# A change to a kernel

A Trainium2 kernel in raw Bass. Each change is traced through the code before it is run; then its result is given, and at the end why.

## The inputs

From the reference program:

~~~python
kernel_name = 'mk_xattn_seq_d4_seqx_r2_4af5ff'
~~~

The reference program's inputs, by name, type and shape:

~~~text
x: float32 [2, 2048, 512]
ctx_2048: float32 [2, 77, 1024]
mask_S_fk1: float32 [2048]
mask_S_fk0: float32 [2048]
L0_xattn_Wq: float32 [512, 1024]
L0_xattn_Wk: float32 [1024, 1024]
L0_xattn_Wv: float32 [1024, 1024]
L0_xattn_Wo: float32 [1024, 512]
L0_xattn_bo: float32 [512]
L0_xattn_token_indices_A: int32 [2]
L0_xattn_token_indices_B: int32 [2]
L1_xattn_wq: float32 [512, 512]
L1_xattn_wk: float32 [1024, 128]
L1_xattn_wv: float32 [1024, 128]
L1_xattn_wo: float32 [512, 512]
L1_xattn_norm_w: float32 [512]
L2_xattn_Wq: float32 [512, 1024]
L2_xattn_Wk: float32 [1024, 1024]
L2_xattn_Wv: float32 [1024, 1024]
L2_xattn_Wo: float32 [1024, 512]
L2_xattn_bo: float32 [512]
L2_xattn_token_indices_A: int32 [2]
L2_xattn_token_indices_B: int32 [2]
L3_xattn_wq: float32 [512, 512]
L3_xattn_wk: float32 [1024, 128]
L3_xattn_wv: float32 [1024, 128]
L3_xattn_wo: float32 [512, 512]
L3_xattn_norm_w: float32 [512]
~~~

## The kernel

This version passes the check below. Parts that the changes do not touch are left out, as marked.

~~~python
from contextlib import ExitStack
import numpy as np
import concourse.bass as bass
from concourse import mybir
ALU = mybir.AluOpType
ACT = mybir.ActivationFunctionType
X = mybir.AxisListType.X
F32 = mybir.dt.float32
F32R = mybir.dt.float32r
I32 = mybir.dt.int32
P = 128
ROUNDS = 2
BATCH, ROWS, C = 2, 2048, 512
TOK, CTX = 77, 1024
HEADS = 16
DENSE_D, GROUP_D, KV_HEADS = 64, 32, 4
INNER = HEADS * DENSE_D
KEYS = HEADS * TOK
TILES = ROWS // P
CT, XT = C // P, CTX // P
PAIRS = INNER // P
CHUNKS = -(-KEYS // P)
BANK = 512
DUOS = TILES // 2
UNROLL = 2
TILE_LOOP = (3, TILES - 3)
ALL_DUOS = BATCH * DUOS
DUO_LOOPS = [(DUOS * b + 1, DUOS * b + DUOS - 3) for b in range(BATCH)]
# ... lines 29 to 44 left out
WINDOW_AT = [0]
for _p in range(PAIRS):
    WINDOW_AT.append(WINDOW_AT[-1] + (-(-(_p + 1) * 2 * TOK // P)) * P - window_start(_p))
def build(nc, x, ctx_t, mask_a, mask_b, d_wq_t, d_wk, d_wv, d_wo, d_bo, d_idx,
          g_wq, g_wk, g_wv, g_wo, g_norm, ident_c, half_c, quarter_c, member_c, select_c, spread_c, token_c, out):
    ctx = ExitStack()
    with ctx:
        def sem(name):
            return ctx.enter_context(nc.semaphore(name))
        def sb(name, shape, dt=F32, scope=ctx):
            return scope.enter_context(nc.sbuf_tensor(name, shape, dt))
        ident = sb("ident", [P, P])
        half = sb("half", [P, 2])
        quarter = sb("quarter", [P, 4])
# ... lines 59 to 61 left out
        norm_sb = sb("norm_sb", [P, CT])
        ctx_sb = sb("ctx_sb", [P, XT, BATCH * TOK])
        x_ring = sb("x_ring", [P, TILES, C])
        wst = [sb("wst0", [P, XT, C])]
# ... lines 66 to 72 left out
        banks = ctx.enter_context(nc.psum_tensor("banks", [P, 8, BANK], F32))
# ... lines 74 to 78 left out
        with ExitStack() as s:
            gq_hi = sb("gq_hi", [P, CT, C], F32R, s)
            gq_lo = sb("gq_lo", [P, CT, C], F32R, s)
            go_hi = sb("go_hi", [P, CT, C], F32R, s)
            go_lo = sb("go_lo", [P, CT, C], F32R, s)
            gk = sb("gk", [P, KV_HEADS, 2, BATCH, 4 * TOK], F32R, s)
# ... lines 85 to 107 left out
        with ExitStack() as s:
            xt_hi = sb("xt_hi", [P, 2, CT, P], F32R, s)
            xt_lo = sb("xt_lo", [P, 2, CT, P], F32R, s)
            pt_hi = sb("pt_hi", [P, CHUNKS, P], F32R, s)
            pt_lo = sb("pt_lo", [P, CHUNKS, P], F32R, s)
            probs = sb("probs", [P, 2, KEYS], F32, s)
            xs = sb("xs", [P, 2, C], F32, s)
        with ExitStack() as s:
            sb("before_probs", [P, 2 * 2 * CT * P + 2 * CHUNKS * P], F32, s)
            v_bd = sb("v_bd", [P, WINDOW_AT[PAIRS]], F32, s)
        with ExitStack() as s:
            gxt_hi = sb("gxt_hi", [P, CT, 2 * P], F32R, s)
            gxt_lo = sb("gxt_lo", [P, CT, 2 * P], F32R, s)
            gpt_hi = sb("gpt_hi", [P, CHUNKS, 2 * P], F32R, s)
# ... lines 122 to 128 stand in the diff
        row_max = small[:, 0:16]
        row_sum = small[:, 16:32]
        row_rcp = small[:, 32:48]
# ... lines 132 to 135 left out
        rms = small[:, 50:52]
        mean_sq = small[:, 52:54]
        exponent = small[:, 54:56]
# ... lines 139 to 145 stand in the diff
        xs_ready = sem("xs_ready")
        x_updated = sem("x_updated")
        w_in = [sem("w_in0"), sem("w_in1")]
        w_first = sem("w_first")
        gw_in = sem("gw_in")
        aux_in = sem("aux_in")
        proj_done, proj_read = sem("proj_done"), sem("proj_read")
        kbd_ready, vbd_ready, zero_done = sem("kbd_ready"), sem("vbd_ready"), sem("zero_done")
        kt_raw, kt_hi_made, kt_lo_made = sem("kt_raw"), sem("kt_hi_made"), sem("kt_lo_made")
        vt_raw, vt_hi_made, vt_lo_made = sem("vt_raw"), sem("vt_hi_made"), sem("vt_lo_made")
        bias_link = sem("bias_link")
        d_xt_raw, d_xt_hi, d_xt_lo = sem("d_xt_raw"), sem("d_xt_hi"), sem("d_xt_lo")
        d_scores, d_biased, d_max = sem("d_scores"), sem("d_biased"), sem("d_max")
        d_shifted, d_exp, d_sum, d_rcp = sem("d_shifted"), sem("d_exp"), sem("d_sum"), sem("d_rcp")
        d_probs, d_bo_added = sem("d_probs"), sem("d_bo_added")
        d_pt_raw, d_pt_hi, d_pt_lo = sem("d_pt_raw"), sem("d_pt_hi"), sem("d_pt_lo")
# ... lines 162 to 168 stand in the diff
        g_sq, g_var, g_rms, g_xn = sem("g_sq"), sem("g_var"), sem("g_rms"), sem("g_xn")
        g_xt_raw, g_xt_hi, g_xt_lo = sem("g_xt_raw"), sem("g_xt_hi"), sem("g_xt_lo")
        g_q, g_qt_hi, g_qt_lo = sem("g_q"), sem("g_qt_hi"), sem("g_qt_lo")
        g_scores, g_max, g_shifted, g_exp = sem("g_scores"), sem("g_max"), sem("g_shifted"), sem("g_exp")
        g_sum_done, g_rcp, g_probs = sem("g_sum_done"), sem("g_rcp"), sem("g_probs")
# ... lines 174 to 183 stand in the diff
            for lo, hi in loops:
                while i < lo:
                    step(i, i)
                    i += 1
                with eng.Fori(0, (hi - lo) // UNROLL) as j:
                    for u in range(UNROLL):
                        step(UNROLL * j + (lo + u), lo + u)
                i = hi
            while i <= last:
                step(i, i)
                i += 1
        def there(i, d, lo=0, n=TILES):
            return not isinstance(i, int) or lo <= i + d < n
        def o_bank(m):
            return 6 if duo(m, 0) else 0
        def duo(m, d):
            return there(m, d, 0, ALL_DUOS)
        def product(pe, dst, pairs, first=True, last=True, check=True):
            n = 3 * len(pairs)
            at = 0
            for (a_hi, a_lo), (b_hi, b_lo) in pairs:
                for a, b in ((a_hi, b_hi), (a_hi, b_lo), (a_lo, b_hi)):
                    mm = pe.matmul(dst, a, b, start=first and at == 0, stop=last and at == n - 1,
# ... lines 207 to 209 left out
        GROUPS = [(ct, h0, nh) for ct in range(CT) for h0, nh in S_BANKS]
        KT_BANKS = (0, 1, 2, 6)
# ... lines 212 to 214 left out
        def key_table_pe(pe, visit, numbers):
            for n in numbers:
                ct, h0, nh = GROUPS[n]
                if n >= len(KT_BANKS):
                    pe.wait_ge(kt_lo_made, visit * len(GROUPS) + n - len(KT_BANKS) + 1)
                for p in range(h0 // 2, (h0 + nh) // 2):
                    at = (p - h0 // 2) * 2 * TOK
                    mm = pe.matmul(banks[:, KT_BANKS[n % 4], at:at + 2 * TOK], wst[0][:, p, ct * P:(ct + 1) * P],
                                   k_bd[:, p, :], start=True, stop=True)
                mm.then_inc(kt_raw, 1)
        def value_table_pe(pe, visit, chunks):
            for c in chunks:
                if c >= len(VT_BANKS):
                    pe.wait_ge(vt_lo_made, visit * CHUNKS + c - len(VT_BANKS) + 1)
                for p in pairs_of(c):
                    at = WINDOW_AT[p] + c * P - window_start(p)
                    mm = pe.matmul(banks[0:rows_of(c), VT_BANKS[c % 3], :], v_bd[:, at:at + rows_of(c)], wst[1][:, p, :],
                                   start=p == pairs_of(c)[0], stop=p == pairs_of(c)[-1])
                mm.then_inc(vt_raw, 1)
        def group_project_k(pe, rnd):
            pe.wait_ge(gw_in, 80 * rnd + 80)
            for kt in range(XT):
                mm = pe.matmul(banks[:, 2, 0:BATCH * TOK], kv_weights(0)[:, kt, :], ctx_sb[:, kt, :], start=kt == 0, stop=kt == XT - 1)
            mm.then_inc(g_proj, 1)
# ... lines 239 to 248 stand in the diff
                pe.wait_ge(xs_ready, g0 + i + 1)
                for ct in range(CT):
                    mm = pe.transpose(banks[:, 6, ct * P:(ct + 1) * P], xs[:, u % 2, ct * P:(ct + 1) * P], ident[:, :])
                mm.then_inc(d_xt_raw, 1)
            def step(i, u):
                g = g0 + i
                if there(i, -2):
                    if isinstance(i, int) and i == 2:
                        pe.wait_ge(vt_lo_made, CHUNKS * (visit + 1))
                    pe.wait_ge(d_probs, g - 1)
                    for k, (c0, ncs) in enumerate(T_BANKS):
                        if there(i, -3):
                            pe.wait_ge(d_pt_lo, 3 * g - 8 + k)
                        for c in range(c0, c0 + ncs):
                            mm = pe.transpose(banks[0:rows_of(c), 3 + k, (c - c0) * P:(c - c0 + 1) * P],
                                              probs[:, u % 2, c * P:c * P + rows_of(c)], ident[:, :])
                        mm.then_inc(d_pt_raw, 1)
                if isinstance(i, int) and i == TILES and b < BATCH - 1:
# ... lines 267 to 269 left out
                if isinstance(i, int) and i == TILES + 1 and b < BATCH - 1:
                    key_table_pe(pe, visit + 1, range(HALF, len(GROUPS)))
                if isinstance(i, int) and i == TILES and b == BATCH - 1:
                    pe.wait_ge(d_biased, 3 * (g0 + TILES))
# ... lines 274 to 279 stand in the diff
                        if there(i, -1):
                            pe.wait_ge(d_biased, 3 * g - 2 + k)
                        cols = slice(h0 * TOK, (h0 + nh) * TOK)
                        product(pe, banks[:, k, 0:nh * TOK],
                                [((xt_hi[:, u % 2, ct, :], xt_lo[:, u % 2, ct, :]), (kt_hi[:, ct, cols], kt_lo[:, ct, cols]))
                                 for ct in range(CT)]).then_inc(d_scores, 1)
                if there(i, 1, 2):
                    turn_x(i + 1, u + 1)
                if there(i, -2):
                    if there(i, -3) or b:
                        pe.wait_ge(x_updated, a0 + i - 2)
                    for c in range(CHUNKS):
# ... lines 292 to 294 left out
                        mm = product(pe, banks[:, 7, :], [((pt_hi[0:r, c, :], pt_lo[0:r, c, :]), (vt_hi[0:r, c, :], vt_lo[0:r, c, :]))],
                                     first=c == 0, last=c == CHUNKS - 1)
# ... lines 297 to 307 left out
            turn_x(0, 0)
            value_table_pe(pe, visit, range(X_AFTER[0], X_AFTER[1]))
            pe.wait_ge(d_xt_lo, g0 + 1)
            turn_x(1, 1)
            value_table_pe(pe, visit, range(X_AFTER[1], CHUNKS))
            sweep(pe, 0, TILES + 1, [TILE_LOOP], step)
        K_BANKS = (5, 2, 3, 4)
        V_BANKS = 3
        V_LOADS = CHUNKS // 2
        def kv_weights(n):
            return wst[0][:, 2 * n:2 * n + 2, :].rearrange("p a n -> p (a n)").rearrange("p (t n) -> p t n", t=XT)
# ... lines 319 to 325 stand in the diff
            def spread_v(numbers):
# ... lines 327 to 333 stand in the diff
                        r = rows_of(c)
                        mm = pe.matmul(banks[0:r, 3 + at % V_BANKS, c % 2 * 2 * P:(c % 2 + 1) * 2 * P],
                                       select[:, c * P % TOK:c * P % TOK + r],
                                       v1[0:TOK, b, :, :].rearrange("p a n -> p (a n)"), start=True, stop=True)
                    mm.then_inc(v_spread, 1)
            def scores(m, u, side):
                d = d0 + m
                for k, (h0, nh) in enumerate(S_BANKS):
                    if side == 0 and duo(m, -1):
                        pe.wait_ge(g_shifted, 6 * d - 2 + k)
                    if side == 1:
                        pe.wait_ge(g_shifted, 6 * d + 1 + k)
                    for grp in range(h0 // 4, -(-(h0 + nh) // 4)):
# ... lines 347 to 349 left out
                        mm = product(pe, banks[:, k, (lo - h0) * TOK:(hi - h0) * TOK],
                                     [((qt_hi[:, u % 2, grp, own], qt_lo[:, u % 2, grp, own]),
                                       (gk[:, grp, 0, u // DUOS, cols], gk[:, grp, 1, u // DUOS, cols]))])
                    mm.then_inc(g_scores, 1)
            def turn_probs(t, side, before):
                pe.wait_ge(g_probs, t + 1)
                for k, (c0, ncs) in enumerate(T_BANKS):
                    if before:
                        pe.wait_ge(g_pt_lo, 3 * t - 2 + k)
                    for c in range(c0, c0 + ncs):
# ... lines 360 to 371 stand in the diff
                if isinstance(m, int) and m == 0:
                    spread_v(range(6, 9))
                if duo(m, -1):
                    turn_probs(2 * d - 1, 1, True)
                if duo(m, 1):
                    pe.wait_ge(g_xt_lo, 2 * d + 4)
                    if isinstance(m, int) and m == -1:
                        pe.wait_ge(wq_lo, CT * (rnd + 1))
                    for g in range(KV_HEADS):
                        if g % 2 == 0 and duo(m, -2):
                            pe.wait_ge(x_updated, a0 + 2 * m - 3 + g // 2)
                        mm = product(pe, banks[:, 6 + g // 2, g % 2 * 2 * P:(g % 2 + 1) * 2 * P],
                                     [((gq_hi[:, ct, g * P:(g + 1) * P], gq_lo[:, ct, g * P:(g + 1) * P]),
# ... lines 385 to 390 stand in the diff
                    spread_v(range(9, BATCH * V_LOADS))
                if duo(m, 0):
                    scores(m, u, 1)
                if duo(m, -1):
                    pe.wait_ge(g_pt_lo, 6 * d)
                    for g in range(KV_HEADS):
# ... lines 397 to 401 left out
                        mm = product(pe, banks[:, o_bank(m) + g // 2, g % 2 * 2 * P:(g % 2 + 1) * 2 * P],
# ... lines 403 to 406 left out
                        if g % 2:
                            mm.then_inc(g_o, 1)
                if isinstance(m, int) and m == 0:
# ... lines 410 to 423 stand in the diff
                    for side in range(2):
                        own = slice(side * P, (side + 1) * P)
                        if not duo(m, 0):
                            pe.wait_ge(x_updated, a0 + 2 * m - 3 + side)
                        for half_of in range(2):
                            pe.wait_ge(g_ot_lo, 2 * d - 1 + half_of)
                            mm = product(pe, banks[:, 6 + side, :], [((ot_hi[:, ct, own], ot_lo[:, ct, own]), (go_hi[:, ct, :], go_lo[:, ct, :]))
# ... lines 431 to 442 stand in the diff
            parts = [of_round(w, rnd)[:, :, q * C:(q + 1) * C] for w in (d_wk, d_wv) for q in range(2)]
            parts += [of_round(d_wq_t, rnd), of_round(d_wo, rnd)]
            act.dma_start(wst[0][:, :, 0:2 * P], parts[0][:, :, 0:2 * P]).then_inc(w_first, 16)
            act.dma_start(wst[0][:, :, 2 * P:4 * P], parts[0][:, :, 2 * P:4 * P]).then_inc(w_in[0], 16)
            act.dma_start(wst[1][:, :, :], parts[1]).then_inc(w_in[1], 16)
# ... lines 448 to 451 left out
            for n in range(4):
                for t in range(4 * n, 4 * n + 4):
                    act.wait_ge(proj_done, 16 * rnd + t + 1)
                    act.activation((k_t if t < PAIRS else v_t)[:, t % PAIRS, :], banks[:, t % 8, 0:BATCH * TOK],
                                   ACT.Copy).then_inc(proj_read, 1)
                act.dma_start(wst[n % 2][:, :, :], parts[n + 2]).then_inc(w_in[n % 2], 16)
        def key_table_act(act, visit, numbers):
            for n in numbers:
                ct, h0, nh = GROUPS[n]
# ... lines 461 to 467 stand in the diff
                act.wait_ge(d_xt_raw, g0 + i + 1)
                if there(i, -2):
                    act.wait_ge(d_scores, 3 * (g0 + i) - 3)
                act.activation(xt_hi[:, u % 2, :, :].rearrange("p t n -> p (t n)"), banks[:, 6, :],
                               ACT.Copy).then_inc(d_xt_hi, 1)
            def step(i, u):
                g = g0 + i
                if there(i, -2):
                    if there(i, -3):
                        act.wait_ge(d_out, g - 2)
                    for k, (c0, ncs) in enumerate(T_BANKS):
                        act.wait_ge(d_pt_raw, 3 * g - 5 + k)
# ... lines 480 to 485 stand in the diff
                    xt_part(i + 1, u + 1)
                if there(i, 0):
                    act.wait_ge(d_shifted, g + 1)
                    act.activation(probs[:, u % 2, :], probs[:, u % 2, :], ACT.Exp, scale=DENSE_SCALE).then_inc(d_exp, 1)
            if b == 0:
                key_table_act(act, visit, range(len(GROUPS)))
            for c in range(CHUNKS):
                if c in X_AFTER:
                    xt_part(X_AFTER.index(c), X_AFTER.index(c))
                r = rows_of(c)
                act.wait_ge(vt_raw, visit * CHUNKS + c + 1)
                act.activation(vt_hi[0:r, c, :], banks[0:r, VT_BANKS[c % 3], :], ACT.Copy).then_inc(vt_hi_made, 1)
            sweep(act, 0, TILES + 1, [TILE_LOOP], step)
        def copy_probs(act, k, bank, dst):
            c0, ncs = T_BANKS[k]
            full = ncs if rows_of(c0 + ncs - 1) == P else ncs - 1
            ins = act.activation(dst[:, c0:c0 + full, :], banks[:, bank, 0:full * P].rearrange("p (c n) -> p c n", n=P), ACT.Copy)
            if full < ncs:
                c, r = c0 + full, rows_of(c0 + full)
                ins = act.activation(dst[0:r, c, :], banks[0:r, bank, full * P:ncs * P], ACT.Copy)
            return ins
        def rest_of_probs(dve, k, bank, hi, lo):
            c0, ncs = T_BANKS[k]
            full = ncs if rows_of(c0 + ncs - 1) == P else ncs - 1
            at = slice(c0, c0 + full)
            ins = dve.tensor_tensor(lo[:, at, :], banks[:, bank, 0:full * P].rearrange("p (c n) -> p c n", n=P),
                                    hi[:, at, :].bitcast(F32), ALU.subtract)
            if full < ncs:
                c, r = c0 + full, rows_of(c0 + full)
                ins = dve.tensor_tensor(lo[0:r, c, :], banks[0:r, bank, full * P:ncs * P],
# ... lines 516 to 521 left out
        def group_act(act, rnd, x0):
            d0 = rnd * ALL_DUOS
# ... lines 524 to 530 left out
            def step(m, u):
# ... lines 532 to 558 left out
                if isinstance(m, int) and m == -3:
                    act.wait_ge(gw_in, 80 * rnd + 80)
                    for ct in range(CT):
                        act.activation(gq_hi[:, ct, :], wst[1][:, ct, :], ACT.Copy, scale=norm_sb[:, ct:ct + 1]).then_inc(wq_hi, 1)
                if duo(m, 2):
                    for side in range(2):
                        act.wait_ge(g_xt_raw, 2 * d + 5 + side)
                        act.activation(duo_columns(gxt_hi[:, :, :], side), banks[:, side, :].rearrange("p (t n) -> p t n", t=CT),
                                       ACT.Copy).then_inc(g_xt_hi, 1)
                if duo(m, 3):
                    act.wait_ge(g_rms, d + 4)
                    act.sem_inc(passed, 1)
# ... lines 571 to 585 stand in the diff
            def linked(ins):
                nonlocal links
                links += 1
                ins.then_inc(bias_link, 1)
# ... lines 590 to 598 left out
            linked(dve.tensor_scalar(m_sb[:, :, :], m_sb[:, :, :], -1.0, 1.0, ALU.mult, ALU.add))
            def outer(dst, s, n):
                mask = m_sb[:, s, :].unsqueeze(2).broadcast_to([P, TILES, TOK])
                token = hot[:, n, :].unsqueeze(1).broadcast_to([P, TILES, TOK])
# ... lines 603 to 608 left out
        def block_diagonal_k(dve, rnd, b):
            dve.tensor_tensor(k_bd[:, :, :].rearrange("p q (h k) -> p q h k", k=TOK),
                              k_t[:, :, b * TOK:(b + 1) * TOK].unsqueeze(2).broadcast_to([P, PAIRS, 2, TOK]),
                              half[:, :].unsqueeze(1).unsqueeze(3).broadcast_to([P, PAIRS, 2, TOK]),
                              ALU.mult).then_inc(kbd_ready, 1)
        def block_diagonal_v(dve, rnd, b):
            dve.wait_ge(zero_done, rnd * BATCH + b + 1)
            for p in range(PAIRS):
                at = WINDOW_AT[p] + 2 * TOK * p - window_start(p)
                ins = dve.tensor_tensor(v_bd[:, at:at + 2 * TOK].rearrange("p (h k) -> p h k", k=TOK),
                                        v_t[:, p, b * TOK:(b + 1) * TOK].unsqueeze(1).broadcast_to([P, 2, TOK]),
                                        half[:, :].unsqueeze(2).broadcast_to([P, 2, TOK]), ALU.mult)
            ins.then_inc(vbd_ready, 1)
        def key_table_dve(dve, visit, numbers):
            for n in numbers:
                ct, h0, nh = GROUPS[n]
                cols = slice(h0 * TOK, (h0 + nh) * TOK)
                dve.wait_ge(kt_hi_made, visit * len(GROUPS) + n + 1)
                dve.tensor_tensor(kt_lo[:, ct, cols], banks[:, KT_BANKS[n % 4], 0:nh * TOK], kt_hi[:, ct, cols].bitcast(F32),
                                  ALU.subtract).then_inc(kt_lo_made, 1)
        def slot(i):
# ... lines 630 to 636 stand in the diff
                dve.wait_ge(d_xt_hi, g0 + i + 1)
                dve.tensor_tensor(xt_lo[:, u % 2, :, :].rearrange("p t n -> p (t n)"), banks[:, 6, :],
                                  xt_hi[:, u % 2, :, :].rearrange("p t n -> p (t n)").bitcast(F32), ALU.subtract).then_inc(d_xt_lo, 1)
            def step(i, u):
                g = g0 + i
                pr = probs[:, u % 2, :]
                if there(i, -3):
                    dve.wait_ge(d_out, g - 2)
                    dve.wait_ge(d_bo_added, g - 2)
                    dve.tensor_tensor(slot(i - 3), banks[:, 7, :], slot(i - 3), ALU.add).then_inc(x_updated, 1)
                if there(i, -2):
                    for k in range(3):
                        dve.wait_ge(d_pt_hi, 3 * g - 5 + k)
                        rest_of_probs(dve, k, 3 + k, pt_hi[:, :, :], pt_lo[:, :, :]).then_inc(d_pt_lo, 1)
                if isinstance(i, int) and i == TILES and b < BATCH - 1:
                    key_table_dve(dve, visit + 1, range(HALF))
# ... lines 653 to 658 stand in the diff
                        dve.wait_ge(d_scores, 3 * g + k + 1)
                        dve.tensor_tensor(heads3(pr[:, h0 * TOK:(h0 + nh) * TOK], nh), heads3(banks[:, k, 0:nh * TOK], nh),
                                          bias.unsqueeze(1).broadcast_to([P, nh, TOK]), ALU.add).then_inc(d_biased, 1)
                if there(i, 1, 2):
                    xt_rest(i + 1, u + 1)
                if there(i, 0):
                    wide = heads3(pr, HEADS)
                    dve.wait_ge(d_biased, 3 * g + 3)
                    dve.tensor_reduce(row_max, wide, X, ALU.max).then_inc(d_max, 1)
                    dve.wait_ge(d_max, g + 1)
                    dve.tensor_tensor(wide, wide, row_max.unsqueeze(2).broadcast_to([P, HEADS, TOK]),
                                      ALU.subtract).then_inc(d_shifted, 1)
                    dve.wait_ge(d_exp, g + 1)
                    dve.tensor_reduce(row_sum, wide, X, ALU.add).then_inc(d_sum, 1)
                    dve.wait_ge(d_sum, g + 1)
                    dve.reciprocal(row_rcp, row_sum).then_inc(d_rcp, 1)
                    dve.wait_ge(d_rcp, g + 1)
                    dve.tensor_tensor(wide, wide, row_rcp.unsqueeze(2).broadcast_to([P, HEADS, TOK]),
                                      ALU.mult).then_inc(d_probs, 1)
                if isinstance(i, int) and i == TILES - 2 and b < BATCH - 1:
                    block_diagonal_k(dve, rnd, b + 1)
# ... lines 680 to 693 left out
        def group_dve(dve, rnd):
            d0 = rnd * ALL_DUOS
            def build_v(numbers):
                for at in numbers:
                    b, n = at // V_LOADS, at % V_LOADS
                    bank = 3 + at % V_BANKS
                    dve.wait_ge(v_spread, BATCH * V_LOADS * rnd + at + 1)
                    for c in (2 * n, 2 * n + 1):
                        r = rows_of(c)
                        rows = banks[0:r, bank, c % 2 * 2 * P:(c % 2 + 1) * 2 * P].rearrange("p (a n) -> p a n", a=2)
                        for g in range(KV_HEADS):
                            if c not in GROUP_CHUNKS[g]:
                                continue
                            s0 = FIRST_SLOT[g] + c - GROUP_CHUNKS[g][0]
                            ins = dve.tensor_tensor(gv[0:r, b, s0, :, :].rearrange("p a (r n) -> p a r n", r=4),
                                                    rows[:, :, g * GROUP_D:(g + 1) * GROUP_D].unsqueeze(2).broadcast_to([r, 2, 4, GROUP_D]),
                                                    member[0:r, s0, :].unsqueeze(1).unsqueeze(3).broadcast_to([r, 2, 4, GROUP_D]),
                                                    ALU.mult)
                    ins.then_inc(v_built, 1)
# ... lines 713 to 737 left out
            def step(m, u):
                d = d0 + m
                if duo(m, 0):
                    shift(2 * d, 0)
                if duo(m, -1):
                    probs_rest(2 * d - 1, 1)
                if isinstance(m, int) and m == 0:
                    build_v(range(6, 8))
                if duo(m, 1):
                    q_rest(d, u, 0)
                if isinstance(m, int) and m == -1:
                    build_v(range(0, 3))
                if duo(m, 0):
                    denominators(2 * d, 0)
                if isinstance(m, int) and m == 0:
                    build_v(range(8, 9))
                if duo(m, 1):
                    q_rest(d, u, 1)
                if isinstance(m, int) and m == 0:
                    build_v(range(9, BATCH * V_LOADS))
                if duo(m, 0):
                    shift(2 * d + 1, 1)
                if duo(m, -1):
                    for half_of in range(2):
                        own = slice(2 * half_of, 2 * half_of + 2)
                        dve.wait_ge(g_ot_hi, 2 * d - 1 + half_of)
                        dve.tensor_tensor(ot_lo[:, own, :], two_groups(banks[:, o_bank(m) + half_of, :], 2),
                                          ot_hi[:, own, :].bitcast(F32), ALU.subtract).then_inc(g_ot_lo, 1)
                if duo(m, 0):
                    denominators(2 * d + 1, 1)
                    probs_rest(2 * d, 0)
                if duo(m, 2):
                    for side in range(2):
                        dve.wait_ge(g_xt_hi, 2 * d + 5 + side)
                        dve.tensor_tensor(duo_columns(gxt_lo[:, :, :], side), two_groups(banks[:, side, :], CT),
                                          duo_columns(gxt_hi[:, :, :], side).bitcast(F32), ALU.subtract).then_inc(g_xt_lo, 1)
                if duo(m, -1):
                    for side in range(2):
# ... lines 776 to 802 stand in the diff
                pool.wait_ge(g_rcp, t + 1)
                wide = heads3(g_pr[:, side, :], HEADS)
                pool.tensor_tensor(wide, wide, g_rcp_of[side].unsqueeze(2).broadcast_to([P, HEADS, TOK]),
                                   ALU.mult).then_inc(g_probs, 1)
            def step(m, u):
                d = d0 + m
                if duo(m, 0):
                    normalise(2 * d, 0)
                    normalise(2 * d + 1, 1)
                if duo(m, 3):
                    pool.wait_ge(g_sq, 2 * d + 8)
                    if duo(m, 2):
                        pool.wait_ge(g_xn, d + 3)
                    pool.sem_inc(passed, 1)
                    pool.tensor_scalar(mean_sq, ssq, 1.0 / C, EPS, ALU.mult, ALU.add).then_inc(g_var, 1)
                    pool.wait_ge(g_var, d + 4)
                    pool.tensor_tensor(rms, mean_sq, exponent, ALU.pow).then_inc(g_rms, 1)
# ... lines 820 to 827 left out
        def _(pe):
            pe.wait_ge(const_in, 16 * 5)
            with pe.Fori(0, ROUNDS) as rnd:
                for n in range(4):
                    for m in range(4):
# ... lines 833 to 840 left out
                        if t >= 8:
                            pe.wait_ge(proj_read, 16 * rnd + t - 7)
                        for kt in range(XT):
# ... lines 844 to 854 stand in the diff
            act.activation(select[:, :], select_raw[:, :], ACT.Copy)
# ... lines 856 to 876 stand in the diff
            pool.wait_ge(exponent_set, 1)
            with pool.Fori(0, ROUNDS) as rnd:
                for b in range(BATCH):
# ... lines 880 to 883 left out
                    for i in range(TILES):
# ... lines 885 to 894 left out
                        if i == 3 and b == BATCH - 1:
                            pool.wait_ge(vt_raw, BATCH * CHUNKS * (rnd + 1))
                            pool.sem_inc(passed, 1)
                            for dst, src in ((kv_weights(0), of_round(g_wk, rnd)), (kv_weights(1), of_round(g_wv, rnd)),
# ... lines 899 to 907 stand in the diff
            for dst, src in ((ident[:, :], ident_c), (half[:, :], half_c), (quarter[:, :], quarter_c), (member[:, :, :], member_c)):
                sp.dma_start(dst, src).then_inc(const_in, 16)
# ... lines 910 to 996 left out
~~~

## The check

Each version is built for the chip and then run in the instruction-level simulator with its race detector on. The run must end, and the outputs must be finite and agree with the reference within bounds. A version can fail by a data race, a semaphore race, a deadlock, NaN or inf, wrong values, a read of memory that it has not written, or a refusal by the build. The simulator fills memory that was never written with NaN and refuses most reads of bytes that still belong to an earlier tile. The race detector takes semaphore waits and drains, with what follows from them, as order. Queue order serves between TensorE's matmuls and transposes, except in the row-tile case below; on another engine it does not order a compute instruction's write after an earlier compute instruction's read, whatever the distance. It also counts as data races, when nothing orders them, two engines on one PSUM bank and 32-partition quadrant, reads included; two matmuls from different row tiles of one tiling mode into one bank and quadrant; and two Pool instructions in which different Q7 cores both read or both write the same 16 partitions, the cores being counted from each operand's start partition. A wait on an engine's compute instruction covers its earlier compute instructions. Most reads of SBUF or PSUM bytes last written under another tensor's name are refused, padding included.

## Change 1, to the kernel above

~~~diff
--- before.py
+++ after.py
@@ -122,7 +122,7 @@
             gpt_lo = sb("gpt_lo", [P, CHUNKS, 2 * P], F32R, s)
             xn = sb("xn", [P, 2, C], F32, s)
         with ExitStack() as s:
-            sb("gxt_place", [P, 2 * CT * 2 * P], F32, s)
+            sb("before_kv", [P, 2 * 2 * CT * P + 2 * CHUNKS * P], F32, s)
             k1 = sb("k1", [P, 2, BATCH * TOK], F32R, s)
             v1 = sb("v1", [P, BATCH, 2, P], F32R, s)
         sb("work_place", [P, 2 * CT * 2 * P + 2 * CHUNKS * 2 * P + 2 * C])
@@ -139,7 +139,7 @@
         x_mid = nc.dram_tensor("x_mid", [BATCH, TILES, P, C], F32, kind="Internal").ap()
         const_in = sem("const_in")
         passed = sem("passed")
-        stage_done = sem("stage_done")
+        round_done = sem("round_done")
         x_there = sem("x_there")
         x_in = [sem(f"x_in{i}") for i in range(TILES)]
         x_out = [sem(f"x_out{i}") for i in range(TILES)]
@@ -162,7 +162,7 @@
         d_out = sem("d_out")
         consts_raw = sem("consts_raw")
         g_proj, kv_hi, kv_lo = sem("g_proj"), sem("kv_hi"), sem("kv_lo")
-        k_spread, k_built = sem("k_spread"), sem("k_built")
+        k_spread, k_built_dve, k_built_act = sem("k_spread"), sem("k_built_dve"), sem("k_built_act")
         v_spread, v_built = sem("v_spread"), sem("v_built")
         wq_hi, wq_lo, wo_hi, wo_lo = sem("wq_hi"), sem("wq_lo"), sem("wo_hi"), sem("wo_lo")
         exponent_set = sem("exponent_set")
@@ -174,10 +174,9 @@
         g_pt_raw, g_pt_hi, g_pt_lo = sem("g_pt_raw"), sem("g_pt_hi"), sem("g_pt_lo")
         g_o, g_ot_hi, g_ot_lo = sem("g_o"), sem("g_ot_hi"), sem("g_ot_lo")
         g_out = sem("g_out")
-        STAGES = 2
-        def stage_end(eng, rnd, n):
-            eng.drain().then_inc(stage_done, 1)
-            eng.wait_ge(stage_done, 4 * STAGES * rnd + 4 * (n + 1))
+        def round_end(eng, rnd):
+            eng.drain().then_inc(round_done, 1)
+            eng.wait_ge(round_done, 4 * rnd + 4)
             eng.sem_inc(passed, 1)
         def sweep(eng, first, last, loops, step):
             i = first
@@ -239,10 +238,10 @@
         def group_project_v(pe):
             for b in range(BATCH):
                 for kt in range(XT):
-                    mm = pe.matmul(banks[0:TOK, b, 0:P], ctx_sb[:, kt, b * TOK:(b + 1) * TOK], kv_weights(1)[:, kt, :],
+                    mm = pe.matmul(banks[0:TOK, 6, b * P:(b + 1) * P], ctx_sb[:, kt, b * TOK:(b + 1) * TOK], kv_weights(1)[:, kt, :],
                                    start=kt == 0, stop=kt == XT - 1)
                 mm.then_inc(g_proj, 1)
-        def dense_pe(pe, rnd, b):
+        def dense_pe(pe, rnd, b, start_group):
             visit = rnd * BATCH + b
             g0, a0 = visit * TILES, (rnd * 2 * BATCH + b) * TILES
             def turn_x(i, u):
@@ -274,6 +273,7 @@
                     group_project_k(pe, rnd)
                 if isinstance(i, int) and i == TILES + 1 and b == BATCH - 1:
                     group_project_v(pe)
+                    start_group()
                 if there(i, 0):
                     pe.wait_ge(d_xt_lo, g + 1)
                     for k, (h0, nh) in enumerate(S_BANKS):
@@ -319,7 +319,7 @@
         def group_pe(pe, rnd, a0):
             d0 = rnd * ALL_DUOS
             def spread_k():
-                pe.wait_ge(kv_lo, 3 * rnd + 1)
+                pe.wait_ge(kv_lo, 3 * rnd + 3)
                 for g in range(KV_HEADS):
                     pe.matmul(banks[:, K_BANKS[g], 0:2 * BATCH * TOK], spread[:, g * P:(g + 1) * P],
                               k1[:, :, :].rearrange("p a n -> p (a n)"), start=True, stop=True).then_inc(k_spread, 1)
@@ -327,7 +327,10 @@
                 for at in numbers:
                     b, n = at // V_LOADS, at % V_LOADS
                     if at < V_BANKS:
-                        pe.wait_ge(k_built, KV_HEADS * rnd + (3, 4, 4)[at])
+                        if at < 2:
+                            pe.wait_ge(k_built_act, 2 * rnd + at + 1)
+                        else:
+                            pe.wait_ge(k_built_dve, 2 * rnd + 1)
                     else:
                         pe.wait_ge(v_built, BATCH * V_LOADS * rnd + at - V_BANKS + 1)
                     for c in (2 * n, 2 * n + 1):
@@ -360,12 +363,21 @@
                         mm = pe.transpose(banks[0:rows_of(c), 3 + k, (c - c0) * P:(c - c0 + 1) * P],
                                           g_pr[:, side, c * P:c * P + rows_of(c)], ident[:, :])
                     mm.then_inc(g_pt_raw, 1)
+            def turn_x(m):
+                pe.wait_ge(g_xn, d0 + m + 3)
+                if duo(m, 0):
+                    pe.wait_ge(g_shifted, 6 * (d0 + m) + 5)
+                for side in range(2):
+                    for ct in range(CT):
+                        mm = pe.transpose(banks[:, side, ct * P:(ct + 1) * P], xn[:, side, ct * P:(ct + 1) * P], ident[:, :])
+                    mm.then_inc(g_xt_raw, 1)
             def step(m, u):
                 d = d0 + m
                 if duo(m, 0):
                     pe.wait_ge(g_qt_lo, 2 * d + 2)
                     if isinstance(m, int) and m == 0:
-                        pe.wait_ge(k_built, KV_HEADS * (rnd + 1))
+                        pe.wait_ge(k_built_dve, 2 * (rnd + 1))
+                        pe.wait_ge(k_built_act, 2 * (rnd + 1))
                     if duo(m, 1):
                         pe.wait_ge(g_xt_lo, 2 * d + 4)
                     scores(m, u, 0)
@@ -385,6 +397,8 @@
                                        (gxt_hi[:, ct, :], gxt_lo[:, ct, :])) for ct in range(CT)])
                         if g % 2:
                             mm.then_inc(g_q, 1)
+                        if isinstance(m, int) and m == -1 and g == 1:
+                            turn_x(m)
                         if isinstance(m, int) and m == -1 and g % 2:
                             spread_v(range(0, 3) if g == 1 else range(3, 5))
                 if isinstance(m, int) and m == 0:
@@ -410,14 +424,8 @@
                     pe.wait_ge(v_built, BATCH * V_LOADS * (rnd + 1))
                 if duo(m, 0):
                     turn_probs(2 * d, 0, duo(m, -1))
-                if duo(m, 2):
-                    pe.wait_ge(g_xn, d + 3)
-                    if duo(m, 0):
-                        pe.wait_ge(g_shifted, 6 * d + 5)
-                    for side in range(2):
-                        for ct in range(CT):
-                            mm = pe.transpose(banks[:, side, ct * P:(ct + 1) * P], xn[:, side, ct * P:(ct + 1) * P], ident[:, :])
-                        mm.then_inc(g_xt_raw, 1)
+                if duo(m, 2) and not (isinstance(m, int) and m == -1):
+                    turn_x(m)
                 if duo(m, -1):
                     if isinstance(m, int) and m == 1:
                         pe.wait_ge(wo_lo, rnd + 1)
@@ -431,12 +439,14 @@
                                                                      for ct in (2 * half_of, 2 * half_of + 1)],
                                          first=half_of == 0, last=half_of == 1)
                         mm.then_inc(g_out, 1)
-            pe.wait_ge(kv_lo, 3 * rnd + 3)
-            step(-2, -2)
-            spread_k()
-            step(-1, -1)
-            spread_v(range(5, 6))
-            sweep(pe, 0, ALL_DUOS, DUO_LOOPS, step)
+            def start():
+                step(-2, -2)
+            def rest():
+                spread_k()
+                step(-1, -1)
+                spread_v(range(5, 6))
+                sweep(pe, 0, ALL_DUOS, DUO_LOOPS, step)
+            return start, rest
         def of_round(w, rnd):
             return w[bass.ds(rnd, 1)].rearrange("r (t p) n -> p (r t) n", p=P)
         def dense_project_act(act, rnd):
@@ -461,7 +471,7 @@
                 act.wait_ge(kt_raw, visit * len(GROUPS) + n + 1)
                 act.activation(kt_hi[:, ct, h0 * TOK:(h0 + nh) * TOK], banks[:, KT_BANKS[n % 4], 0:nh * TOK],
                                ACT.Copy).then_inc(kt_hi_made, 1)
-        def dense_act(act, rnd, b):
+        def dense_act(act, rnd, b, start_group):
             visit = rnd * BATCH + b
             g0 = visit * TILES
             def xt_part(i, u):
@@ -480,6 +490,8 @@
                         copy_probs(act, k, 3 + k, pt_hi[:, :, :]).then_inc(d_pt_hi, 1)
                 if isinstance(i, int) and i == TILES and b < BATCH - 1:
                     key_table_act(act, visit + 1, range(HALF))
+                if isinstance(i, int) and i == TILES and b == BATCH - 1:
+                    start_group()
                 if isinstance(i, int) and i == TILES + 1 and b < BATCH - 1:
                     key_table_act(act, visit + 1, range(HALF, len(GROUPS)))
                 if there(i, 1, 2):
@@ -571,15 +583,25 @@
                     for side in range(2):
                         ins = act.activation(xn[:, side, :], ring(m, u, 6 + side), ACT.Copy, scale=rms[:, side:side + 1])
                     ins.then_inc(g_xn, 1)
-            act.wait_ge(g_proj, 3 * rnd + 1)
-            act.activation(k1[:, 0, :], banks[:, 2, 0:BATCH * TOK], ACT.Copy).then_inc(kv_hi, 1)
-            for b in range(BATCH):
-                act.wait_ge(g_proj, 3 * rnd + b + 2)
-                act.activation(v1[0:TOK, b, 0, :], banks[0:TOK, b, 0:P], ACT.Copy).then_inc(kv_hi, 1)
-            step(-3, -3)
-            step(-2, -2)
-            act.activation(go_hi[:, :, :], wst[0][:, 4:8, :], ACT.Copy).then_inc(wo_hi, 1)
-            sweep(act, -1, ALL_DUOS, DUO_LOOPS, step)
+            def start():
+                step(-3, -3)
+            def rest():
+                act.wait_ge(g_proj, 3 * rnd + 1)
+                act.activation(k1[:, 0, :], banks[:, 2, 0:BATCH * TOK], ACT.Copy).then_inc(kv_hi, 1)
+                for b in range(BATCH):
+                    act.wait_ge(g_proj, 3 * rnd + b + 2)
+                    act.activation(v1[0:TOK, b, 0, :], banks[0:TOK, 6, b * P:(b + 1) * P], ACT.Copy).then_inc(kv_hi, 1)
+                step(-2, -2)
+                for g in range(2, KV_HEADS):
+                    act.wait_ge(k_spread, KV_HEADS * rnd + g + 1)
+                    for h in range(4):
+                        ins = act.activation(gk[:, g, :, :, h * TOK:(h + 1) * TOK].rearrange("p a b k -> p (a b) k"),
+                                             banks[:, K_BANKS[g], 0:2 * BATCH * TOK].rearrange("p (b k) -> p b k", k=TOK),
+                                             ACT.Copy, scale=quarter[:, h:h + 1])
+                    ins.then_inc(k_built_act, 1)
+                act.activation(go_hi[:, :, :], wst[0][:, 4:8, :], ACT.Copy).then_inc(wo_hi, 1)
+                sweep(act, -1, ALL_DUOS, DUO_LOOPS, step)
+            return start, rest
         BIAS_LINKS = 20
         def bias_dve(dve, rnd):
             links = 0
@@ -630,7 +652,7 @@
             return x_ring[:, i, :] if isinstance(i, int) else x_ring[:, bass.ds(i, 1), :].rearrange("p a n -> p (a n)")
         def heads3(ap, nh):
             return ap.rearrange("p (h k) -> p h k", h=nh)
-        def dense_dve(dve, rnd, b):
+        def dense_dve(dve, rnd, b, start_group):
             visit = rnd * BATCH + b
             g0, a0 = visit * TILES, (rnd * 2 * BATCH + b) * TILES
             def xt_rest(i, u):
@@ -653,6 +675,8 @@
                 if isinstance(i, int) and i == TILES + 1 and b < BATCH - 1:
                     key_table_dve(dve, visit + 1, range(HALF, len(GROUPS)))
                     block_diagonal_v(dve, rnd, b + 1)
+                if isinstance(i, int) and i == TILES + 1 and b == BATCH - 1:
+                    start_group()
                 if there(i, 0):
                     bias = bias8[:, i, :] if isinstance(i, int) else bias8[:, bass.ds(i, 1), :].rearrange("p a n -> p (a n)")
                     for k, (h0, nh) in enumerate(S_BANKS):
@@ -776,27 +800,30 @@
                         dve.wait_ge(g_out, 2 * d - 1 + side)
                         own = ring(m, u, side - 2)
                         dve.tensor_tensor(own, banks[:, 6 + side, :], own, ALU.add).then_inc(x_updated, 1)
-            dve.wait_ge(kv_hi, 3 * rnd + 1)
-            dve.tensor_tensor(k1[:, 1, :], banks[:, 2, 0:BATCH * TOK], k1[:, 0, :].bitcast(F32), ALU.subtract).then_inc(kv_lo, 1)
-            for b in range(BATCH):
-                dve.wait_ge(kv_hi, 3 * rnd + b + 2)
-                dve.tensor_tensor(v1[0:TOK, b, 1, :], banks[0:TOK, b, 0:P], v1[0:TOK, b, 0, :].bitcast(F32),
-                                  ALU.subtract).then_inc(kv_lo, 1)
-            for ct in range(CT):
-                dve.wait_ge(wq_hi, CT * rnd + ct + 1)
-                dve.scalar_tensor_tensor(gq_lo[:, ct, :], wst[1][:, ct, :], norm_sb[:, ct:ct + 1], gq_hi[:, ct, :].bitcast(F32),
-                                         ALU.mult, ALU.subtract).then_inc(wq_lo, 1)
-            step(-2, -2)
-            for g in range(KV_HEADS):
-                dve.wait_ge(k_spread, KV_HEADS * rnd + g + 1)
-                dve.tensor_tensor(gk[:, g, :, :, :].rearrange("p a b (r k) -> p (a b) r k", k=TOK),
-                                  banks[:, K_BANKS[g], 0:2 * BATCH * TOK].rearrange("p (b k) -> p b k", k=TOK).unsqueeze(2)
-                                  .broadcast_to([P, 2 * BATCH, 4, TOK]),
-                                  quarter[:, :].unsqueeze(1).unsqueeze(3).broadcast_to([P, 2 * BATCH, 4, TOK]),
-                                  ALU.mult).then_inc(k_built, 1)
-            step(-1, -1)
-            build_v(range(3, 6))
-            sweep(dve, 0, ALL_DUOS, DUO_LOOPS, step)
+            def start():
+                for ct in range(CT):
+                    dve.wait_ge(wq_hi, CT * rnd + ct + 1)
+                    dve.scalar_tensor_tensor(gq_lo[:, ct, :], wst[1][:, ct, :], norm_sb[:, ct:ct + 1], gq_hi[:, ct, :].bitcast(F32),
+                                             ALU.mult, ALU.subtract).then_inc(wq_lo, 1)
+                dve.wait_ge(kv_hi, 3 * rnd + 1)
+                dve.tensor_tensor(k1[:, 1, :], banks[:, 2, 0:BATCH * TOK], k1[:, 0, :].bitcast(F32), ALU.subtract).then_inc(kv_lo, 1)
+                for b in range(BATCH):
+                    dve.wait_ge(kv_hi, 3 * rnd + b + 2)
+                    dve.tensor_tensor(v1[0:TOK, b, 1, :], banks[0:TOK, 6, b * P:(b + 1) * P], v1[0:TOK, b, 0, :].bitcast(F32),
+                                      ALU.subtract).then_inc(kv_lo, 1)
+                step(-2, -2)
+            def rest():
+                for g in range(2):
+                    dve.wait_ge(k_spread, KV_HEADS * rnd + g + 1)
+                    dve.tensor_tensor(gk[:, g, :, :, :].rearrange("p a b (r k) -> p (a b) r k", k=TOK),
+                                      banks[:, K_BANKS[g], 0:2 * BATCH * TOK].rearrange("p (b k) -> p b k", k=TOK).unsqueeze(2)
+                                      .broadcast_to([P, 2 * BATCH, 4, TOK]),
+                                      quarter[:, :].unsqueeze(1).unsqueeze(3).broadcast_to([P, 2 * BATCH, 4, TOK]),
+                                      ALU.mult).then_inc(k_built_dve, 1)
+                step(-1, -1)
+                build_v(range(3, 6))
+                sweep(dve, 0, ALL_DUOS, DUO_LOOPS, step)
+            return start, rest
         def group_pool(pool, rnd):
             d0 = rnd * ALL_DUOS
             def normalise(t, side):
@@ -844,11 +871,11 @@
                             mm = pe.matmul(banks[:, t % 8, 0:BATCH * TOK], wst[n % 2][:, kt, m * P:(m + 1) * P],
                                            ctx_sb[:, kt, :], start=kt == 0, stop=kt == XT - 1)
                         mm.then_inc(proj_done, 1)
+                start_group, rest_of_group = group_pe(pe, rnd, (rnd * 2 * BATCH + BATCH) * TILES)
                 for b in range(BATCH):
-                    dense_pe(pe, rnd, b)
-                stage_end(pe, rnd, 0)
-                group_pe(pe, rnd, (rnd * 2 * BATCH + BATCH) * TILES)
-                stage_end(pe, rnd, 1)
+                    dense_pe(pe, rnd, b, start_group)
+                rest_of_group()
+                round_end(pe, rnd)
         @block.scalar
         def _(act):
             act.wait_ge(consts_raw, 16 * 2)
@@ -856,21 +883,21 @@
             act.activation(spread[:, :], spread_raw[:, :], ACT.Copy)
             with act.Fori(0, ROUNDS) as rnd:
                 dense_project_act(act, rnd)
+                start_group, rest_of_group = group_act(act, rnd, (rnd * 2 * BATCH + BATCH) * TILES)
                 for b in range(BATCH):
-                    dense_act(act, rnd, b)
-                stage_end(act, rnd, 0)
-                group_act(act, rnd, (rnd * 2 * BATCH + BATCH) * TILES)
-                stage_end(act, rnd, 1)
+                    dense_act(act, rnd, b, start_group)
+                rest_of_group()
+                round_end(act, rnd)
         @block.vector
         def _(dve):
             dve.wait_ge(const_in, 16 * 5)
             with dve.Fori(0, ROUNDS) as rnd:
                 bias_dve(dve, rnd)
+                start_group, rest_of_group = group_dve(dve, rnd)
                 for b in range(BATCH):
-                    dense_dve(dve, rnd, b)
-                stage_end(dve, rnd, 0)
-                group_dve(dve, rnd)
-                stage_end(dve, rnd, 1)
+                    dense_dve(dve, rnd, b, start_group)
+                rest_of_group()
+                round_end(dve, rnd)
         @block.gpsimd
         def _(pool):
             pool.memset(exponent, -0.5).then_inc(exponent_set, 1)
@@ -899,9 +926,8 @@
                                              (wst[0][:, 4:8, :], of_round(g_wo, rnd)), (wst[1][:, 0:4, :], of_round(g_wq, rnd)),
                                              (norm_sb[:, :], g_norm[bass.ds(rnd, 1)].rearrange("r p n -> p (r n)"))):
                                 pool.dma_start(dst, src).then_inc(gw_in, 16)
-                stage_end(pool, rnd, 0)
                 group_pool(pool, rnd)
-                stage_end(pool, rnd, 1)
+                round_end(pool, rnd)
         @block.sync
         def _(sp):
             sp.dma_start(ctx_sb[:, :, :], ctx_t.rearrange("(t p) n -> p t n", p=P)).then_inc(const_in, 16)
~~~

### Trace

1. Hunks in order.
 - `gxt_place` becomes `before_kv`, which moves `k1` and `v1`.
 - `stage_done` becomes `round_done`; the drain between dense and group goes.
 - `k_built` splits into `k_built_dve` and `k_built_act`.
 - `group_project_v` writes `banks[0:TOK, 6, b*P:(b+1)*P]` instead of banks 0 and 1.
 - `dense_pe` calls `start_group` at i=17 (b=1).
 - `spread_k` waits `kv_lo` 3*rnd+3; `spread_v` waits on the split semaphores.
 - The xn transposes become `turn_x(m)`, called earlier at m=-1; PE, ACT and DVE group code splits into start and rest.
 - ACT starts at i=16 and DVE at i=17; ACT builds `gk` for g=2,3.
 - The blocks drop one end-of-stage call each.

2. Placement. In words per partition: CHUNKS = 10. The dense scope has xt_hi 0..1024, xt_lo ..2048, pt_hi ..3328, pt_lo ..4608, probs slot 0 ..5840, slot 1 ..7072, xs ..8096. The filler is 2*2*4*128 + 2*10*128 = 4608, so k1 is 4608..4916 and v1 4920..5432, inside probs slot 0. Tile 15 uses slot 1. Does ACT overwrite slot 0 while PE still transposes tile 14? ACT enters `rest` after its step 17, which waited `d_pt_raw` up to 3*g0+48. PE issued tile 14's transposes in step 16, before those, and a wait covers earlier instructions. Slot 0 is free.

3. xn is 7168..8192, over xs. ACT writes it in `start` at i=16. Dense xs for tile 15 is read by PE in `turn_x(15)`, and ACT waited `d_xt_raw` g0+16 in its step 14. The only later dense readers would be further tiles, and there are none. Probs ends at 7072, so xn does not touch it.

4. gq_hi at ACT step 16. If it lies over the key tables, the scores of tile 15 (PE step 15) precede the transposes of step 16 that ACT waited for. The scope lines that place kt and vt are left out; no fault is read from them.

5. Hang check. PE step 17: tile 15 transposes, `group_project_v`, then `step(-2)`, that is `turn_x(-2)`, waiting `g_xn` d0+1. ACT supplies it in `step(-3)` at i=16, after `g_rms` d0+1 from Pool, which needs only its dense work and `g_sq` 2*d0+2. DVE `start` in step 17 needs `kv_hi`, from ACT `rest`, reached after ACT step 17, whose `d_pt_raw` waits PE meets before start. DVE has already added tile 14 and made tile 15's pt_lo by then, so PE's later `x_updated` and `d_pt_lo` waits are met. DVE `step(-2)` waits `g_xt_hi` 2*d0+1; ACT `step(-2)` gives it after PE `turn_x(-2)`. No cycle appears.

6. Banks 0 and 1 for `turn_x(-2)`. Their last readers are DVE bias adds. PE waited `d_biased` 3*(g0+16) at i=16. This closes.

7. k_built counts: DVE makes 2 per round (g=0,1 in banks 5,2), ACT 2 per round (g=2,3 in banks 3,4). `spread_v` at=0 writes bank 3 after act 2*rnd+1; at=1 writes bank 4 after 2*rnd+2; at=2 writes bank 5 after dve 2*rnd+1. Each bank has its own reader waited for, and `quarter` is the per-partition scale of each head.

8. Bank 6 as the target of `group_project_v`. Former users: dense `turn_x` writes it, ACT and DVE read it. PE waited `d_xt_lo` g0+16 in step 15, so those reads are over. The two batches' accumulation groups run one after the other, so the start flag of b=1 clears only bits that b=0 no longer needs. Values survive.

9. Do the readers of bank 6 meet its writer? PE: 8 matmuls for b=0 into columns 0..127, `g_proj` becomes 3*rnd+2; with no wait, 8 matmuls for b=1 into columns 128..255 of the same bank, partitions 0..76, quadrants 0 to 2; `g_proj` becomes 3*rnd+3. ACT in `rest`: `act.wait_ge(g_proj, 3 * rnd + b + 2)`; for b=0 that is 3*rnd+2, then `act.activation(v1[0:TOK, b, 0, :], banks[0:TOK, 6, b * P:(b + 1) * P], ...)`. This wait is met when only b=0 is done. In round 0: ACT reads at `g_proj` 2 while PE writes b=1 until 3.

10. Could something before it hold ACT until b=1 is finished? ACT's step 17 waits `d_out` g0+15 (tile 14, PE step 16) and `d_pt_raw` to 3*g0+48 (transposes before `group_project_v`). Then `g_proj` 3*rnd+1, the k projection of step 16. None covers the b=1 matmuls. The Trainium skill's PSUM page puts the conflict at bank and 32-partition quadrant, not at address, so disjoint columns do not help. Before the change banks 0 and 1 kept the two apart.

11. A second pair in the same bank: DVE waits `kv_hi` 3*rnd+2 and reads bank 6 columns 0..127 plus `v1`; ACT after that increment waits only `g_proj` 3*rnd+3 and reads bank 6 columns 128..255. ACT never waits for `kv_lo` here. Two engines read one bank and quadrant unordered, which that page also counts as a collision.

12. The other moves. `turn_x(-1)` after g=1 writes banks 0 and 1 after `g_xt_lo` 2*d0+2, waited at the top of that block, so their old readers are done. ACT `gk` writes follow `k_spread`, hence all dense PE work.

13. Weighing. Placement, the start ordering and the counts close. The unordered bank 6 pairs, PE b=1 writes against ACT's b=0 read and ACT's b=1 read against DVE's b=0 read, are missing order on every schedule and come in the first round. The values would probably be right in the simulator; the forecast is a race report on PSUM bank 6.

Verdict before the run: it fails with a data race (chance of passing: 4 in 100).

### Result

The version failed with a data race.

~~~text
PsumBankConflict: PSUM bank conflict (core 0): Activation READ(banks) and the earlier PE WRITE(banks) both use PSUM bank 6, partitions 0-31, and nothing orders them: the earlier instruction is PE instruction #2780 and engine Activation is only synchronized with PE instructions through #2772.
Prior Instruction I-2337 :  PE Matmult out=[dt.float32@banks_set+3200:[[4096, 77], [1, 128]]] in=[dt.float32@wst0_set+1920:[[4096, 128], [1, 128]], dt.float32@ctx_sb_set+1155:[[1232, 128], [1, 77]]] start_tensor_calc=False stop_tensor_calc=True tile_size=(128, 128) tile_position=(0, 0)  update:S[g_proj]++1
Current Instruction I-6167 : ACT Activation wait:S[g_proj]>=R[Activation_tmp_6164] out=[dt.float32r@v1_set:[[512, 77], [1, 128]]] in=[dt.float32@banks_set+3072:[[4096, 77], [1, 128]], 0, 1, 0] func=ActivationFunctionType.Copy  update:S[kv_hi]++1
~~~

## Trying a fix

Steps 9 and 10 found the reported pair: Activation I-6167 against PE #2780, I-2337, in bank 6, with Activation synchronized only through #2772. Step 11 adds the ACT and DVE reads. `g_proj` and `kv_hi` must each reach `3 * rnd + 3` before those reads.

~~~diff
--- before.py
+++ after.py
@@ -590,5 +590,5 @@
                 act.activation(k1[:, 0, :], banks[:, 2, 0:BATCH * TOK], ACT.Copy).then_inc(kv_hi, 1)
                 for b in range(BATCH):
-                    act.wait_ge(g_proj, 3 * rnd + b + 2)
+                    act.wait_ge(g_proj, 3 * rnd + 3)
                     act.activation(v1[0:TOK, b, 0, :], banks[0:TOK, 6, b * P:(b + 1) * P], ACT.Copy).then_inc(kv_hi, 1)
                 step(-2, -2)
@@ -809,5 +809,5 @@
                 dve.tensor_tensor(k1[:, 1, :], banks[:, 2, 0:BATCH * TOK], k1[:, 0, :].bitcast(F32), ALU.subtract).then_inc(kv_lo, 1)
                 for b in range(BATCH):
-                    dve.wait_ge(kv_hi, 3 * rnd + b + 2)
+                    dve.wait_ge(kv_hi, 3 * rnd + 3)
                     dve.tensor_tensor(v1[0:TOK, b, 1, :], banks[0:TOK, 6, b * P:(b + 1) * P], v1[0:TOK, b, 0, :].bitcast(F32),
                                       ALU.subtract).then_inc(kv_lo, 1)
~~~

ACT now reads bank 6 after both batches' matmuls, and DVE reads it after both ACT copies; PE reuses it only after `kv_lo` 3*rnd+3. No cycle arises: PE raises `g_proj` before needing these copies, and ACT makes both before waiting for anything from DVE's `start`. Counts per round stay 3. The remaining risk is a hidden fault of the early start: left-out lines for the ring, its DMAs and the squares no longer have the dense-to-group drain. Chance of passing: 77 in 100.

The patched version passed the check.

The pass confirms that the reported pair is ordered under the two raised waits; by the code the ACT wait alone orders it, but no run tested either alone. The DVE wait rests on step 11's reading of the code. This cures the fault. It gives up the overlap of batch 0's copies with batch 1's matmuls, and of the two engines' reads; the single bank 6 and the early start stay. One `g_proj` increment after the batch loop would also order the ACT reads, but the count per round would become 2, so the `g_proj` waits of ACT would have to change with it. The patched version was not run on a chip.

## Why change 1 failed

The deciding rule, stated by the check and by the Trainium skill's PSUM page, is that two engines on one bank and 32-partition quadrant need an order even at disjoint columns. Before the change, the batches' separate banks 0 and 1 let a per-batch wait suffice.

A chip would be harmed when the accesses overlap in time: the PSUM page measured TensorE writes against ScalarE reads, disjoint columns included, as `PSUM_COLLISION` with wrong read data. This kernel on a chip: not run.

The trace in hindsight. The forecast of a race report on PSUM bank 6 was right. Steps 9 and 10 decided it, and they hold; the message names exactly their pair.

Step 11's second pair is sound from the code but was not reported. The patched version orders it too, since DVE's value reads now wait until ACT has made both copies. The trace did not list a third pair, DVE's read of batch 0 against PE's matmuls of batch 1: `kv_hi` at `3 * rnd + 2` followed only `g_proj` at `3 * rnd + 2`. The raised waits order that pair as well.

Step 4 left open a placement that rests on left-out lines. The later pass supports the start ordering and placement of steps 2 to 7 and 12 in the simulator. Step 13's remark that the values would probably be right is a guess that no run tested.

To carry over. When results that had separate PSUM banks are packed into one, check that each read is ordered, before or after, with every matmul into the same bank and 32-partition quadrant, and that reads there by two engines are ordered with each other, even where the columns are disjoint.
